# A change to a kernel

A Trainium2 kernel in raw Bass. Each change is traced through the code before it is run; then its result is given, and at the end why.

## The inputs

From the reference program:

~~~python
kernel_name = 'mk_metaformer_d1_conv_nchw256_r4_5e6be4'
~~~

The reference program's inputs, by name, type and shape:

~~~text
x: float32 [8, 64, 16, 16]
L0_conv_w_qkv: float32 [192, 64]
L0_conv_w_dw: float32 [192, 1, 5, 5]
L0_conv_w_pw: float32 [24, 8, 8]
L0_conv_w_proj: float32 [64, 128]
L0_conv_bn_gamma: float32 [64]
L0_conv_bn_beta: float32 [64]
L0_conv_bn_mean: float32 [64]
L0_conv_bn_var: float32 [64]
L0_ffn_Wg: float32 [64, 8]
L0_ffn_bg: float32 [8]
L0_ffn_W1: float32 [8, 64, 256]
L0_ffn_b1: float32 [8, 256]
L0_ffn_W2: float32 [8, 256, 64]
L0_ffn_b2: float32 [8, 64]
~~~

## The kernel

This version passes the check below. Parts that the changes do not touch are left out, as marked.

~~~python
from contextlib import ExitStack
import concourse.bass as bass
from concourse import mybir
import numpy as np
F32 = mybir.dt.float32
F32R = mybir.dt.float32r
ALU = mybir.AluOpType
ACT = mybir.ActivationFunctionType
AX = mybir.AxisListType
B, C, H, W = 8, 64, 16, 16
N = H * W
G, I = 24, 8
QKV = G * I
DY = DX = 5
PAD = DY // 2
HEADS = 16
HD = HEADS * I
HH = HD // 2
KW = HH + 1
NW = HD + HEADS
E, HID, KC = 8, 256, 2
PAIRS = B // 2
PARTS = 2
OF_PART = PAIRS // PARTS
TILES = 4
PT = TILES * 128
LN_C_EPS, LN_T_EPS, BN_EPS, ATT_EPS = 1e-6, 1e-5, 1e-5, 1e-15
C_HEAD = 0
C_PAR = C_HEAD + HEADS
C_IOTA = C_PAR + 2
C_END = C_IOTA + E
LOW = 64
SPAN = 11
BLOCK = 4
SHIFTS, FIRST_SHIFT, PADDED = 8, -2, 12
LATE_SIZE = 6400
def constants():
    c = np.zeros((128, C_END), np.float32)
    p = np.arange(128)
    c[:, C_HEAD:C_HEAD + HEADS] = (p // I)[:, None] == np.arange(HEADS)
    c[:, C_PAR:C_PAR + 2] = ((p // H) % 2)[:, None] == np.arange(2)
    c[:, C_IOTA:C_IOTA + E] = np.arange(E)
    s = np.zeros((DX, I, SPAN, I), np.float32)
    for dx in range(DX):
        for i in range(I):
            s[dx, i, dx + 3, i] = 1
    return c, s.reshape(DX * I, SPAN * I)
def build(nc, x, w_qkv, w_dw, w_pw, w_proj, vectors, wg, w1, b1, w2, b2, consts, select, out):
    ctx = ExitStack()
    with ctx:
        def sb(name, shape, dt=F32):
            return ctx.enter_context(nc.sbuf_tensor(name, shape, dt))
        def sem(name):
            return ctx.enter_context(nc.semaphore(name))
        X = sb("X", [128, 4 * N])
        CEN = sb("CEN", [128, 128])
        IDT = sb("IDT", [128, 128])
        CST = sb("CST", [128, C_END])
        SEL = sb("SEL", [DX * I, SPAN * I])
        WD = sb("WD", [DX * I, G * DY])
        PW = sb("PW", [128, G, I])
        WQ = sb("WQ", [128, QKV])
        WQC = sb("WQC", [128, QKV])
        WARM = sb("WARM", [128, 128])
        WP = sb("WP", [128, C])
        VEC = sb("VEC", [128, 4 * C + E])
        WG = sb("WG", [128, E])
        W1 = sb("W1", [128, E * HID])
        B1 = sb("B1", [128, E * KC])
        W2 = sb("W2", [128, E * KC, C])
        B2 = sb("B2", [128, E])
        INV = sb("INV", [128, 2, C])
        BIAS = sb("BIAS", [128, C])
        HALF = sb("HALF", [128, C])
        EULER = sb("EULER", [128, 16])
        EPS1 = sb("EPS1", [128, 1])
        WPS = sb("WPS", [128, 2, C])
        WPM = sb("WPM", [128, 1])
        WGS = sb("WGS", [128, 2, E], F32R)
        WT = sb("WT", [2 * OF_PART * E, PARTS, N])
        W1H, W1L = sb("W1H", [128, E * HID], F32R), sb("W1L", [128, E * HID], F32R)
        PWQ = sb("PWQ", [128, 3, 2, I])
        RS = sb("RS", [128, SHIFTS, 2 * 3 * DY])
        BANDS = sb("BANDS", [128, 3 * 2 * DY, PADDED * I])
        LATE = sb("LATE", [128, LATE_SIZE])
        XP = sb("XP", [128, 4 * N])
        WY = sb("WY", [128, 4, N])
        STATS = sb("STATS", [128, 16, 6])
        VAR1 = sb("VAR1", [128, 4, 16])
        DEV1 = sb("DEV1", [128, 16])
        NWT = sb("NWT", [128, 3, 16])
        R1 = sb("R1", [128, 8, 2])
        MS = sb("MS", [128, 16, 3 * HD])
        MSQ = sb("MSQ", [128, PAIRS, 3, 8, BLOCK, I])
        HEADWISE = sb("HEADWISE", [128, 2, 3 * 8 * 128])
        QP = HEADWISE[:, 0, :].rearrange("p (q g t) -> p q g t", q=3, g=2)
        CV = HEADWISE[:, 1, :].rearrange("p (n r t) -> p n r t", n=3, r=4)
        XB = sb("XB", [128, 2, 16, C])
        XBM = sb("XBM", [128, 16])
        SQ2 = sb("SQ2", [128, 2, TILES, C + 1])
        KR = sb("KR", [128, PAIRS, 4, HD])
        VM = sb("VM", [128, PAIRS, 2, 4, 2, KW])
        KV = sb("KV", [128, 2, 2, NW])
        DEN = sb("DEN", [128, 2, TILES, HEADS])
        SM = sb("SM", [128, PAIRS, 2, TILES])
        XS = sb("XS", [128, PAIRS, PT], F32R)
        PLACE = sb("PLACE", [128, 16, E], mybir.dt.uint32)
        GAP = sb("GAP", [128, 5, 16])
        WDN = sb("WDN", [128, 2, PAIRS, 2, E])
        taken = [0]
        def late(*dims):
            first = taken[0]
            taken[0] += int(np.prod(dims))
            assert taken[0] <= LATE_SIZE
            names = " ".join("abcde"[:len(dims)])
            return LATE[:, first:taken[0]].rearrange(f"p ({names}) -> p {names}", **dict(zip("abcde", dims)))
        HRING, IN_MS = 16, 12
        over = HEADWISE[:, :, :].rearrange("p k t -> p (k t)")
        hidden_more = over[:, 0:(HRING - IN_MS) * PT].rearrange("p (a b) -> p a b", b=PT)
        WB = over[:, (HRING - IN_MS) * PT:(HRING - IN_MS) * PT + 2 * E * N].rearrange("p (a b c) -> p a b c", a=2, b=E)
        QT = late(2, 2, N)
        ATT = late(2, TILES, HD)
        ATTT = late(2, PT)
        X2 = late(8, 2, C)
        XC2 = late(2, TILES, C)
        XHL = late(2, TILES, 2, C)
        LOGITS = late(16, E)
        LARGEST = late(16, E)
        ONEHOT = late(2, 16, E)
        def hidden(n):
            slot = n % HRING
            return MS[:, :, :].rearrange("p j c -> p (j c)")[:, PT * slot:PT * slot + PT] if slot < IN_MS \
                else hidden_more[:, slot - IN_MS, :]
        WH = W1[:, 0:2 * PT].rearrange("p (k t) -> p k t", k=2)
        outs = XP[:, :].rearrange("p (s n) -> p s n", s=PAIRS)
        PAR = CST[:, C_PAR:C_PAR + 2]
        PS = ctx.enter_context(nc.psum_tensor("PS", [128, 8, 512], F32))
        SOFTMAX_PARTS = slice(0, OF_PART * TILES), slice(OF_PART * TILES, PAIRS * TILES)
        STATS_BANKS, WQC_BANK, WARM_BANK = (0, 1, 6, 2), 7, 7
        WARM_UPS, TILE_BANKS = 3, (7, 5)
        RS_BANK = 3
        XT_BANKS = (3, 4)
        QKV_BANKS = (0, 1), (2, 6), (3, 4), (5, 7)
        TURNED_BANKS = (0, 1), (2, 6), (3, 4)
        CONV_BANKS = (5, 7, 0, 1), (2, 6, 3, 4), (5, 7, 0, 1)
        BACK_BANKS = (5, 7), (2, 6), (3, 4)
        CHAIN_BANK = (6, 0, 2, 4)
        H_FEW, H_MANY, FEW = (6, 7), (0, 1, 6, 7), 6
        Y_BANKS, LAST_Y_BANKS = (2, 3, 4), (2, 3, 4, 5, 6, 7, 0, 1)
        TOKEN_BANK = 5
        GATE_BANKS = 1, 4
        QUAD = 4
        WEIGHTED, ADDED_BY_POOL = 6, 4
# ... lines 154 to 159 left out
        pads_set = sem("pads_set")
        pwq_made, zeros_set = sem("pwq_made"), sem("zeros_set")
        rs_ready, rs_copied = sem("rs_ready"), sem("rs_copied")
        tokens_up, stats_done = sem("tokens_up"), sem("stats_done")
        wqc_ready, wqc_copied = sem("wqc_ready"), sem("wqc_copied")
# ... lines 165 to 171 left out
        bn_guarded, inv_ready, wps_ready = sem("bn_guarded"), sem("inv_ready"), sem("wps_ready")
        w_high, w_low = sem("w_high"), sem("w_low")
        ones_set, k_ready, v_more = sem("ones_set"), sem("k_ready"), sem("v_more")
        sq2_wanted, sq2_ready = sem("sq2_wanted"), sem("sq2_ready")
# ... lines 176 to 179 left out
        A_KV, A_NUM, A_ATTT, A_XT = 1, 2, 3, 4
        B_QT, B_NUM, B_PROJ = 1, 2, 3
# ... lines 182 to 189 left out
        def in_token_order(k, first, last):
            pixels = slice(first, last)
            return (XP[:, 512 * k:512 * k + 512].rearrange("p (r q t) -> p r q t", q=4, r=4)[:, pixels],
                    X[:, 512 * k:512 * k + 512].rearrange("p (t q r) -> p r q t", q=4, r=4)[:, pixels])
        def pixel(j, rows):
            return XP[rows, 128 * j:128 * j + 128]
        def qkv_heads(j, h):
            pair, xr = divmod(j, 4)
            return (MSQ[:, 2 * h + pair, :, :, xr, :].rearrange("p q h i -> p h q i"),
                    PS[:, QKV_BANKS[j // 2][h], QKV * (j % 2):QKV * (j % 2) + QKV]
                    .rearrange("p (h q i) -> p h q i", q=3, i=I))
        def first_half(s, q):
            return MSQ[:, s, q].rearrange("p h x i -> p x h i")
        def h_bank(n):
            return H_FEW[n % 2] if n < FEW else H_MANY[(n - FEW) % 4]
        def h_before(n):
            return max((m for m in range(n) if h_bank(m) == h_bank(n)), default=None)
        def both_halves(n, k):
            return PS[:, BACK_BANKS[n][k], :].rearrange("p (f x c) -> p f x c", f=2, x=4)
        def second_half(n, s):
            half, k = divmod(s, 2)
            return both_halves(n, k)[:, half]
        def masked_v(s, b):
            return (VM[:, s, 0, :, b, 0:HH].rearrange("p x (h i) -> p x h i", h=8), first_half(s, 2), PAR[:, b:b + 1])
        def y_part(s, e):
            bank, at = (LAST_Y_BANKS[min(e, WEIGHTED)], 0) if s == PAIRS - 1 else (Y_BANKS[(E * s + e) // 2 % 3], N * (e % 2))
            return bank, at, at + N
        def band_factors(q, g):
            return (BANDS[:, DY * (2 * q + g):DY * (2 * q + g) + DY, 2 * I:2 * I + SHIFTS * I]
                    .rearrange("p d (x o) -> p d x o", o=I),
                    RS[:, :, 3 * DY * g + DY * q:3 * DY * g + DY * q + DY].rearrange("p x d -> p d x").unsqueeze(3)
                    .broadcast_to([128, DY, SHIFTS, I]),
                    PWQ[:, q, g, :].unsqueeze(1).unsqueeze(1).broadcast_to([128, DY, SHIFTS, I]))
        spread = nc.dram_tensor("spread_dram", (PAIRS, 2 * E, N), F32, kind="Internal").ap()
        block = ctx.enter_context(nc.Block())
        @block.sync
        def _(sp):
# ... lines 227 to 235 left out
            for h in range(2):
                sp.dma_start(WG[C * h:C * h + C, :], wg).then_inc(w1_in, 16)
                sp.dma_start(W1[C * h:C * h + C, :].rearrange("c (e n) -> c e n", e=E),
                             w1.rearrange("e c n -> c e n")).then_inc(w1_in, 16)
            sp.dma_start(W2[:, :, :].rearrange("p k c -> p (k c)"), w2).then_inc(w2_in, 16)
            sp.dma_start(B1[:, :], b1).then_inc(b1_in, 16)
            for h in range(2):
                sp.dma_start(B2[C * h:C * h + C, :], b2).then_inc(b2_in, 16)
            def write_weights(part):
                sp.wait_ge(wt_read, part + 1)
                sp.dma_start(spread[OF_PART * part:OF_PART * (part + 1)].rearrange("s r n -> (s r) n"),
                             WT[:, part, :]).then_inc(wt_out, 16)
                sp.wait_ge(wt_out, 16 * (part + 1))
            def spread_weights(s):
                if s >= 2:
                    sp.wait_ge(y_read, E * (s - 1))
                parts = ((0, 1), (1, 2), (2, 4)) if s == 0 else ((0, 2), (2, 4))
                for first, last in parts:
                    for b in range(2):
                        i = sp.dma_start(WB[C * b:C * b + C, s % 2, 2 * first:2 * last, :],
                                         spread[s, E * b + 2 * first:E * b + 2 * last, :].unsqueeze(0)
                                         .broadcast_to([C, 2 * (last - first), N]))
                        i.then_inc(wb_in[s % 2][first], 16)
            def spread_over_hidden():
                sp.wait_ge(w_low, 3)
                for k in range(2):
                    sp.dma_start(WH[:, k, :].rearrange("p (b n) -> p b n", b=2),
                                 spread[PAIRS - 1].rearrange("(b e) n -> e b n", b=2)[WEIGHTED + k].unsqueeze(0)
                                 .broadcast_to([128, 2, N])).then_inc(wh_in, 16)
            def store(s):
                sp.wait_ge(out_ready, s + 1)
                sp.dma_start(out[2 * s:2 * s + 2].rearrange("b c y x -> (b c) (y x)"), outs[:, s, :]).then_inc(stored, 16)
# ... lines 268 to 280 left out
        def _(pool):
            pool.memset(WARM[:, :], 0.0).then_inc(warm_set, 1)
            pool.memset(IDT[:, :], 1.0).then_inc(ones_made, 1)
            pool.wait_ge(ones_made, 1)
# ... lines 285 to 287 left out
            pool.wait_ge(ones_made, 2)
            for h in range(2):
                same = slice(C * h, C * h + C)
                pool.memset(CEN[same, same], -1.0 / C).then_inc(ones_made, 1)
            pool.wait_ge(ones_made, 4)
            pool.affine_select(out=CEN[:, :], in_=CEN[:, :], pattern=[[1, 128]], compare_op=ALU.not_equal,
                               fill=1.0 - 1.0 / C, base=0, channel_multiplier=-1).then_inc(centre_made, 1)
            pool.memset(EPS1[:, :], LN_C_EPS).then_inc(pads_set, 1)
            pool.memset(HALF[:, :], -0.5).then_inc(pads_set, 1)
            pool.memset(EULER[:, :], float(np.e)).then_inc(pads_set, 1)
            pool.memset(SQ2[:, :, :, C:C + 1], LN_T_EPS).then_inc(pads_set, 1)
            pool.memset(KV[:, :, :, :], 0.0).then_inc(pads_set, 1)
            pool.memset(BANDS[:, :, 0:2 * I], 0.0).then_inc(zeros_set, 1)
            pool.memset(BANDS[:, :, (PADDED - 2) * I:PADDED * I], 0.0).then_inc(zeros_set, 1)
            pool.wait_ge(pads_set, 5)
            for k in range(2):
                pool.wait_ge(x_in[k], 16)
                pool.tensor_copy(*in_token_order(k, 2 - k, 3 - k)).then_inc(xp_p, 1)
            pool.wait_ge(cst_in, 16)
            pool.tensor_copy(VM[:, :, :, :, :, HH].rearrange("p s h r b -> p (s h r) b"),
                             PAR.unsqueeze(1).broadcast_to([128, 8 * PAIRS, 2])).then_inc(ones_set, 1)
            pool.wait_ge(pw_in, 16)
            pool.wait_ge(ones_set, 1)
            for r in range(4):
                rows = slice(32 * r, 32 * r + 32)
                pool.tensor_copy(PWQ[rows, :, :, :], PW[rows].rearrange("p (g r q) o -> p r q g o", g=2, r=4)[:, r])\
                    .then_inc(pwq_made, 1)
            pool.wait_ge(pwq_made, 4)
            pool.wait_ge(rs_copied, 1)
            for n in range(3):
                for g in range(2):
# ... lines 319 to 329 left out
            def deviation(s):
                pool.wait_ge(v2_ready, s + 1)
                pool.tensor_tensor(SM[:, s, 1, :], SM[:, s, 0, :], HALF[:, 0:TILES], ALU.pow).then_inc(r2_ready, 1)
            def exponential(part):
                tiles = SOFTMAX_PARTS[part]
                pool.wait_ge(gap_ready, part + 1)
                pool.tensor_tensor(GAP[:, 1, tiles], EULER[:, tiles], GAP[:, 0, tiles], ALU.pow).then_inc(exp_ready, 1)
            deviation(0)
# ... lines 338 to 350 left out
        def _(act):
# ... lines 352 to 358 left out
            def scale_qkv(j, h):
                act.wait_ge(qkv_ready, j // 2 + 1)
                to, of = qkv_heads(j, h)
                act.activation(to, of, ACT.Copy, scale=R1[:, j, h:h + 1]).then_inc(scaled_s, 1)
            def copy_rs():
                act.wait_ge(rs_ready, 1)
                act.activation(RS[:, :, :].rearrange("p x d -> p (x d)"), PS[:, RS_BANK, 0:SHIFTS * 2 * 3 * DY], ACT.Copy)\
                    .then_inc(rs_copied, 1)
# ... lines 367 to 375 left out
            def fill_qp(n):
                act.wait_ge(heads_turned, 2 * n + 2)
                act.activation(QP[:, 2 - n, 1, :], PS[:, TURNED_BANKS[n][1], :], ACT.Copy).then_inc(qp_s, 1)
            def take_conv(n):
                for r in (2, 3):
                    act.wait_ge(conv_ready, 4 * n + r + 1)
                    act.activation(CV[:, n, r, :], PS[:, CONV_BANKS[n][r], 0:256], ACT.Copy).then_inc(cv_s, 1)
            def split_high():
                act.preload_act_table(ACT.Gelu)
                act.wait_ge(w1_in, 64)
                act.activation(W1H[:, :], W1[:, :], ACT.Copy).then_inc(w_high, 1)
                act.activation(WGS[:, 0, :], WG[:, :], ACT.Copy).then_inc(w_high, 1)
            def first_heads(s):
                act.activation(KR[:, s, :, 0:HH].rearrange("p x (h i) -> p x h i", h=8), first_half(s, 1), ACT.Relu)\
                    .then_inc(k_ready, 1)
                for b in range(2):
                    to, of, one = masked_v(s, b)
                    act.activation(to, of, ACT.Copy, scale=one)
            def second_k(k):
                act.wait_ge(back_turned, 2 + k + 1)
                act.activation(KR[:, :, :, HH:HD].rearrange("p (f k) x c -> p k f x c", k=2)[:, k], both_halves(1, k),
                               ACT.Relu).then_inc(k_ready, 1)
# ... lines 398 to 403 left out
            for s in range(3):
                first_heads(s)
            take_conv(0)
            first_heads(3)
            split_high()
            take_conv(1)
            for k in range(2):
                second_k(k)
            take_conv(2)
            def relu_qt(s):
                act.wait_ge(b_filled[s], B_QT)
                if s >= 2:
                    act.wait_ge(b_filled[s - 2], B_NUM)
                for b in range(2):
                    i = act.activation(
                        QT[:, s % 2, b, :].rearrange("p (y q r) -> p r q y", q=4, r=4),
                        PS[:, CHAIN_BANK[s] + 1, :].rearrange("p (r q b y) -> p b r q y", r=4, q=4, b=2)[:, b],
                        ACT.Relu)
                i.then_inc(b_read[s], 1)
            def copy_attt(s):
                act.wait_ge(a_filled[s], A_ATTT)
                if s >= 2:
                    act.wait_ge(b_filled[s - 2], B_PROJ)
                act.activation(ATTT[:, s % 2, :], PS[:, CHAIN_BANK[s], :], ACT.Copy).then_inc(a_read[s], 1)
            def square_xc(s):
                act.wait_ge(sq2_wanted, s + 1)
                if s >= 2:
                    act.wait_ge(v2_ready, s - 1)
                act.activation(SQ2[:, s % 2, :, 0:C], XC2[:, s % 2], ACT.Square, scale=C ** -0.5).then_inc(sq2_ready, 1)
            def copy_xs(s):
                act.wait_ge(a_filled[s], A_XT)
                act.activation(XS[:, s, :], PS[:, CHAIN_BANK[s], :], ACT.Copy).then_inc(a_read[s], 1)
            def read_tokens(s):
                act.wait_ge(turned, s + 1)
                if s % OF_PART == 0:
                    act.activation(WT[:, s // OF_PART, :], PS[0:2 * OF_PART * E, TOKEN_BANK, N:2 * N], ACT.Copy)\
                        .then_inc(wt_read, 1)
                act.activation(outs[:, s, :], PS[:, TOKEN_BANK, 0:N], ACT.Copy).then_inc(tokens_read, 1)
            def gelu(s, e):
                for k in range(KC * e, KC * e + KC):
                    n = KC * E * s + k
                    act.wait_ge(h_ready, n + 1)
                    if n >= HRING:
                        act.wait_ge(w2_done, (n - HRING) // KC + 1)
                    act.activation(hidden(n), PS[:, h_bank(n), :], ACT.Gelu, bias=B1[:, k:k + 1]).then_inc(gelu_done, 1)
            act.wait_ge(b1_in, 16)
            def second_q(s):
                act.wait_ge(back_turned, 4 + s % 2 + 1)
                act.activation(MS[:, 4 * s:4 * s + 4, HH:HD], second_half(2, s), ACT.Copy).then_inc(q_s, 1)
# ... lines 453 to 489 left out
        def _(dve):
            chain = [0]
            def link(i):
                chain[0] += 1
                i.then_inc(v_chain, 1)
                dve.wait_ge(v_chain, chain[0])
            def order_tokens(k):
                dve.wait_ge(x_in[k], 16)
                dve.tensor_copy(*in_token_order(k, 0, 2 - k)).then_inc(xp_v, 1)
            def statistics(k):
                for jp in (2 * k, 2 * k + 1):
                    dve.wait_ge(tokens_up, jp + 1)
                    for n in range(4):
                        i = dve.bn_stats(STATS[:, 4 * jp + n, :], PS[:, STATS_BANKS[jp], C * n:C * n + C])
                i.then_inc(stats_done, 1)
# ... lines 505 to 508 left out
            dve.wait_ge(stats_done, 2)
            dve.tensor_tensor(VAR1[:, 0, :], STATS[:, :, 1], STATS[:, :, 4], ALU.subtract)
            link(dve.tensor_tensor(VAR1[:, 1, :], STATS[:, :, 2], STATS[:, :, 5], ALU.add))
            link(dve.scalar_tensor_tensor(out=VAR1[:, 2, :], in0=VAR1[:, 0, :], scalar=0.25, in1=VAR1[:, 0, :],
# ... lines 513 to 525 left out
            def scale_qkv(j):
                dve.wait_ge(qkv_ready, j // 2 + 1)
                to, of = qkv_heads(j, 0)
                dve.tensor_scalar(to, of, R1[:, j, 0:1], None, ALU.mult).then_inc(scaled_v, 1)
            for j in range(8):
                scale_qkv(j)
            def fill_qp(n):
                dve.wait_ge(heads_turned, 2 * n + 1)
                dve.tensor_copy(QP[:, 2 - n, 0, :], PS[:, TURNED_BANKS[n][0], :]).then_inc(qp_v, 1)
            def take_conv(n):
                for r in (0, 1):
                    dve.wait_ge(conv_ready, 4 * n + r + 1)
                    dve.tensor_copy(CV[:, n, r, :], PS[:, CONV_BANKS[n][r], 0:256]).then_inc(cv_v, 1)
            def second_v(k):
                dve.wait_ge(back_turned, k + 1)
                for b in range(2):
                    dve.tensor_scalar(VM[:, :, 1, :, b, 0:HH].rearrange("p (f k) x c -> p k f x c", k=2)[:, k],
                                      both_halves(0, k), PAR[:, b:b + 1], None, ALU.mult).then_inc(v_more, 1)
            def second_q(s):
                dve.wait_ge(back_turned, 4 + s % 2 + 1)
                dve.tensor_copy(MS[:, 4 * s:4 * s + 4, HH:HD], second_half(2, s)).then_inc(q_v, 1)
            def normalisation():
                dve.wait_ge(inv_ready, 2)
                dve.wait_ge(vec_in, 16)
                dve.wait_ge(wp_in, 16)
                link(dve.tensor_tensor(INV[:, 0, :], INV[:, 1, :], VEC[:, 0:C], ALU.mult))
                link(dve.tensor_tensor(BIAS[:, :], VEC[:, 2 * C:3 * C], INV[:, 0, :], ALU.mult))
                link(dve.tensor_tensor(BIAS[:, :], VEC[:, C:2 * C], BIAS[:, :], ALU.subtract))
                link(dve.tensor_tensor(WPS[:, 0, :], WP[:, :], INV[:, 0, :], ALU.mult))
                link(dve.tensor_reduce(WPM[:, :], WPS[:, 0, :], AX.X, ALU.add))
                dve.scalar_tensor_tensor(out=WPS[:, 1, :], in0=WPM[:, :].broadcast_to([128, C]), scalar=-1.0 / C,
                                         in1=WPS[:, 0, :], op0=ALU.mult, op1=ALU.add).then_inc(wps_ready, 1)
            def residual():
                for k in range(2):
                    dve.wait_ge(xt_ready, k + 1)
                    i = dve.tensor_tensor(
                        XB[:, 0, :, :].rearrange("p (h t) c -> p t h c", h=2)[:, 4 * k:4 * k + 4],
                        PS[:, XT_BANKS[k], :].rearrange("p (t h c) -> p t h c", t=4, h=2),
                        BIAS[:, :].unsqueeze(1).unsqueeze(1).broadcast_to([128, 4, 2, C]), ALU.add)
                    i.then_inc(xb_ready, 1)
            def centred_residual():
                dve.wait_ge(xb_ready, 2)
                link(dve.tensor_reduce(XBM[:, :], XB[:, 0, :, :], AX.X, ALU.add))
                link(dve.scalar_tensor_tensor(out=XB[:, 1, :, :], in0=XBM[:, :].unsqueeze(2).broadcast_to([128, 16, C]),
                                              scalar=-1.0 / C, in1=XB[:, 0, :, :], op0=ALU.mult, op1=ALU.add))
            fill_qp(0)
            fill_qp(1)
            fill_qp(2)
            dve.wait_ge(cst_in, 16)
            take_conv(0)
            for k in range(2):
                second_v(k)
            normalisation()
            take_conv(1)
            residual()
            take_conv(2)
            def read_kv(s):
                dve.wait_ge(a_filled[s], A_KV)
                if s >= 2:
                    dve.wait_ge(b_filled[s - 2], B_NUM)
                kv = PS[:, CHAIN_BANK[s], 0:2 * KW].rearrange("p (b v) -> p b v", b=2)
                own = CST[:, C_HEAD:C_HEAD + HEADS].unsqueeze(1)
                for half in range(2):
                    rows, heads = slice(HH * half, HH * half + HH), slice(8 * half, 8 * half + 8)
                    dve.tensor_tensor(KV[rows, s % 2, :, rows].rearrange("p b (h v) -> p b h v", v=I),
                                      kv[rows, :, 0:HH].rearrange("p b (h v) -> p b h v", v=I),
                                      own[rows, :, heads].unsqueeze(3).broadcast_to([HH, 2, 8, I]), ALU.mult)
                dve.tensor_tensor(KV[:, s % 2, :, HD:NW], kv[:, :, HH:KW].broadcast_to([128, 2, HEADS]),
                                  own.broadcast_to([128, 2, HEADS]), ALU.mult).then_inc(a_read[s], 1)
            def attend(s):
                dve.wait_ge(a_filled[s], A_NUM)
                dve.wait_ge(b_filled[s], B_NUM)
                nd = PS[:, CHAIN_BANK[s]:CHAIN_BANK[s] + 2, 0:2 * NW].rearrange("p k (t v) -> p k t v", t=2)
                link(dve.tensor_scalar(DEN[:, 0, :, :].rearrange("p (k t) h -> p k t h", k=2), nd[:, :, :, HD:NW],
                                       ATT_EPS, None, ALU.add))
                link(dve.reciprocal(DEN[:, 1, :, :].rearrange("p t h -> p (t h)"),
                                    DEN[:, 0, :, :].rearrange("p t h -> p (t h)")))
                if s >= 2:
                    dve.wait_ge(a_filled[s - 2], A_ATTT)
                for k, read in enumerate((a_read[s], b_read[s])):
                    dve.tensor_tensor(
                        ATT[:, s % 2, 2 * k:2 * k + 2, :].rearrange("p t (h v) -> p t h v", v=I),
                        nd[:, k, :, 0:HD].rearrange("p t (h v) -> p t h v", v=I),
                        DEN[:, 1, 2 * k:2 * k + 2, :].unsqueeze(3).broadcast_to([128, 2, HEADS, I]), ALU.mult)\
                        .then_inc(read, 1)
            def projected(s):
                return PS[:, CHAIN_BANK[s] + 1, :].rearrange("p (t k c) -> p k t c", t=TILES, k=2)
            def centre(s):
                dve.wait_ge(b_filled[s], B_PROJ)
                if s >= 2:
                    dve.wait_ge(xh_ready, s - 1)
                dve.tensor_tensor(XC2[:, s % 2], projected(s)[:, 1], XB[:, 1, TILES * s:TILES * s + TILES, :], ALU.add)\
                    .then_inc(sq2_wanted, 1)
            def whole(s):
                dve.tensor_tensor(X2[:, 2 * s:2 * s + 2].rearrange("p h b c -> p b h c"),
                                  projected(s)[:, 0].rearrange("p (b h) c -> p b h c", b=2),
                                  XB[:, 0, TILES * s:TILES * s + TILES, :].rearrange("p (b h) c -> p b h c", b=2),
                                  ALU.add).then_inc(b_read[s], 1)
            def variance(s):
                dve.wait_ge(sq2_ready, s + 1)
                dve.tensor_reduce(SM[:, s, 0, :], SQ2[:, s % 2], AX.X, ALU.add).then_inc(v2_ready, 1)
            def scale(s):
                dve.wait_ge(r2_ready, s + 1)
                dve.wait_ge(sq2_wanted, s + 1)
                if s >= 2:
                    dve.wait_ge(a_filled[s - 2], A_XT)
                dve.tensor_tensor(XHL[:, s % 2, :, 0, :].bitcast(F32R), XC2[:, s % 2],
                                  SM[:, s, 1, :].unsqueeze(2).broadcast_to([128, TILES, C]), ALU.mult).then_inc(hi_ready, 1)
            def low(s):
                dve.wait_ge(hi_ready, s + 1)
                for t in range(TILES):
                    i = dve.scalar_tensor_tensor(out=XHL[:, s % 2, t, 1, :].bitcast(F32R), in0=XC2[:, s % 2, t],
                                                 scalar=SM[:, s, 1, t:t + 1], in1=XHL[:, s % 2, t, 0, :],
                                                 op0=ALU.mult, op1=ALU.subtract)
                i.then_inc(xh_ready, 1)
            def read_gates(part):
                tiles = SOFTMAX_PARTS[part]
                count = tiles.stop - tiles.start
                dve.wait_ge(gate_ready, part + 1)
                logits = LOGITS[:, tiles, :]
                of = PS[:, GATE_BANKS[part], 0:2 * E * count].rearrange("p (t k e) -> p k t e", k=2, e=E)
                link(dve.tensor_tensor(logits, of[:, 0], VEC[:, 4 * C:4 * C + E].unsqueeze(1)
                                       .broadcast_to([128, count, E]), ALU.add))
                dve.tensor_tensor(logits, of[:, 1], logits, ALU.add).then_inc(gate_read, 1)
                dve.wait_ge(gate_read, part + 1)
            def gaps(part):
                tiles = SOFTMAX_PARTS[part]
                for t in range(tiles.start, tiles.stop):
                    i = dve.max(LARGEST[:, t, :], LOGITS[:, t, :])
                link(i)
                dve.tensor_tensor(GAP[:, 0, tiles], LARGEST[:, tiles, 1], LARGEST[:, tiles, 0],
                                  ALU.subtract).then_inc(gap_ready, 1)
            def places(part):
                tiles = SOFTMAX_PARTS[part]
                for t in range(tiles.start, tiles.stop):
                    i = dve.max_index(PLACE[:, t, :], LARGEST[:, t, :], LOGITS[:, t, :])
                link(i)
                for k in range(2):
                    shape = [128, tiles.stop - tiles.start, E]
                    i = dve.tensor_tensor(ONEHOT[:, k, tiles, :], CST[:, C_IOTA:C_IOTA + E].unsqueeze(1).broadcast_to(shape),
                                          PLACE[:, tiles, k:k + 1].broadcast_to(shape), ALU.is_equal)
                link(i)
            def softmax(part):
                tiles, pairs = SOFTMAX_PARTS[part], slice(OF_PART * part, OF_PART * (part + 1))
                O1, O2 = ONEHOT[:, 0, tiles], ONEHOT[:, 1, tiles]
                ex, dn, q1, q2 = (GAP[:, k, tiles] for k in (1, 2, 3, 4))
                def wide(v):
                    return v.unsqueeze(2).broadcast_to([128, tiles.stop - tiles.start, E])
                dve.wait_ge(exp_ready, part + 1)
                link(dve.tensor_scalar(dn, ex, 1.0, None, ALU.add))
                link(dve.reciprocal(q1, dn))
# ... lines 677 to 683 left out
            def combine(s, ep):
# ... lines 685 to 693 left out
                def weigh(e):
                    bank, at, end = y_part(s, e)
                    dve.scalar_tensor_tensor(out=WY[:, e % 4, :], in0=PS[:, bank, at:end],
                                             scalar=B2[:, e:e + 1], in1=WB[:, s % 2, e, :], op0=ALU.add, op1=ALU.mult)\
                        .then_inc(y_read, 1)
                def add_up(e):
                    dve.wait_ge(y_read, E * s + e + 1)
                    i = dve.tensor_tensor(outs[:, s, :], outs[:, s, :], WY[:, e % 4, :], ALU.add)
                    if e == E - 1:
                        i.then_inc(out_ready, 1)
                    else:
                        link(i)
# ... lines 706 to 710 left out
            def weigh_hidden(e):
                dve.wait_ge(wh_in, 32)
                for k in range(KC):
                    n = KC * (E * (PAIRS - 1) + e) + k
                    dve.wait_ge(gelu_done, n + 1)
                    i = dve.tensor_tensor(hidden(n), hidden(n), WH[:, e - WEIGHTED, :], ALU.mult)
                i.then_inc(weighted, 1)
            def add_biases():
                s = PAIRS - 1
                dve.wait_ge(tokens_read, PAIRS)
                for first in (0, 2):
                    dve.wait_ge(wb_in[s % 2][first], 32 * (s // 2 + 1))
                for e in range(WEIGHTED, E):
                    i = dve.scalar_tensor_tensor(out=outs[:, s, :], in0=WB[:, s % 2, e, :], scalar=B2[:, e:e + 1],
                                                 in1=outs[:, s, :], op0=ALU.mult, op1=ALU.add)
                    if e == E - 1:
                        i.then_inc(biased, 1)
                    else:
                        link(i)
            def weigh_last(e):
                s = PAIRS - 1
                dve.wait_ge(w2_done, E * s + e + 1)
                if e == 0:
                    dve.wait_ge(out_ready, s)
                if e >= 4:
                    dve.wait_ge(added, e - 3)
                bank, at, end = y_part(s, e)
                dve.scalar_tensor_tensor(out=WY[:, e % 4, :], in0=PS[:, bank, at:end],
                                         scalar=B2[:, e:e + 1], in1=WB[:, s % 2, e, :], op0=ALU.add, op1=ALU.mult)\
                    .then_inc(y_read, 1)
            def finish():
                s = PAIRS - 1
                dve.wait_ge(added, ADDED_BY_POOL)
                for e in range(ADDED_BY_POOL, WEIGHTED):
                    dve.wait_ge(y_read, E * s + e + 1)
                    link(dve.tensor_tensor(outs[:, s, :], outs[:, s, :], WY[:, e % 4, :], ALU.add))
                dve.wait_ge(w2_done, E * PAIRS)
                bank, at, end = y_part(s, WEIGHTED)
                dve.tensor_tensor(outs[:, s, :], PS[:, bank, at:end], outs[:, s, :], ALU.add).then_inc(out_ready, 1)
            def split_low(part):
                cols = slice(E * HID // 2 * part, E * HID // 2 * (part + 1))
                dve.tensor_tensor(W1L[:, cols], W1[:, cols], W1H[:, cols].bitcast(F32), ALU.subtract).then_inc(w_low, 1)
            second_q(1)
            second_q(3)
            dve.wait_ge(w_high, 2)
            split_low(0)
            read_kv(0)
            centred_residual()
            split_low(1)
            dve.tensor_tensor(WGS[:, 1, :], WG[:, :], WGS[:, 0, :].bitcast(F32), ALU.subtract).then_inc(w_low, 1)
            read_kv(1)
            attend(0)
            read_kv(2)
            attend(1)
            centre(0)
            whole(0)
            variance(0)
            attend(2)
            read_kv(3)
            scale(0)
            low(0)
            centre(1)
# ... lines 773 to 800 left out
            add_biases()
            weigh_hidden(WEIGHTED)
            weigh_last(0)
            weigh_hidden(WEIGHTED + 1)
            for e in range(1, WEIGHTED):
                weigh_last(e)
            finish()
        @block.tensor
        def _(pe):
            def mm(bank, cols, lhsT, rhs, start, stop, parts=128):
                return pe.matmul(PS[0:parts, bank, cols[0]:cols[1]], lhsT, rhs, start=start, stop=stop)
            pe.wait_ge(warm_set, 1)
            def warm_up(count):
                for _ in range(count):
                    mm(WARM_BANK, (0, 128), WARM[:, :], WARM[:, :], True, True)
            def warm_up_tiles(height, columns):
                for row in range(128 // height):
                    for col in range(4):
                        strip = slice(height * row, height * row + height)
                        pe.matmul(PS[32 * col:32 * col + 32, TILE_BANKS[row % 2], 0:columns], WARM[strip, 0:32],
                                  WARM[strip, 0:128] if columns == 128 else
                                  WARM[strip, :].unsqueeze(1).broadcast_to([height, columns // 128, 128]),
                                  start=True, stop=True)
            warm_up(WARM_UPS)
            warm_up_tiles(64, 512)
            def turn_tokens(k):
                pe.wait_ge(xp_v, k + 1)
                for j in range(4 * k, 4 * k + 4):
                    if j % 4 == 2 - k:
                        pe.wait_ge(xp_p, k + 1)
                    if j % 4 == 3 - k:
                        pe.wait_ge(xp_s, k + 1)
                    i = pe.transpose(PS[:, STATS_BANKS[j // 2], 128 * (j % 2):128 * (j % 2) + 128],
                                     pixel(j, slice(0, 128)), IDT[:, :])
                    if j % 2 == 1:
                        i.then_inc(tokens_up, 1)
            def centre_weights():
                pe.wait_ge(centre_made, 1)
                pe.wait_ge(wq_in, 32)
                mm(WQC_BANK, (0, QKV), CEN[:, :], WQ[:, :], True, True).then_inc(wqc_ready, 1)
            def rs():
                pe.wait_ge(sel_in, 16)
                pe.wait_ge(dw_in, 16)
                for n in range(SHIFTS):
                    for r in range(4):
                        at = 2 * 3 * DY * n
                        i = pe.matmul(PS[32 * r:32 * r + 32, RS_BANK, at:at + 2 * 3 * DY].rearrange("p (g d) -> p g d", g=2),
                                      SEL[:, I * (SHIFTS - 1 - n):I * (SHIFTS - 1 - n) + BLOCK * I],
                                      WD[:, :].rearrange("k (g r d) -> k r g d", g=2, r=4)[:, r], start=True, stop=True)
                i.then_inc(rs_ready, 1)
            def qkv(jp):
                for j in (2 * jp, 2 * jp + 1):
                    for h in (0, 1) if j % 2 == 0 else (1, 0):
                        rows = slice(C * h, C * h + C)
                        i = mm(QKV_BANKS[jp][h], (QKV * (j % 2), QKV * (j % 2) + QKV),
                               pixel(j, rows), WQC[rows, :], True, True)
                i.then_inc(qkv_ready, 1)
            pe.wait_ge(ident_made, 1)
            turn_tokens(0)
            warm_up(1)
            turn_tokens(1)
            centre_weights()
            rs()
            pe.wait_ge(wqc_copied, 1)
            pe.wait_ge(stats_done, 2)
            qkv(0)
            qkv(1)
            pe.wait_ge(rs_copied, 1)
            qkv(2)
            qkv(3)
            def turn_heads(n, pairs, last):
                for g in range(2):
                    for s in pairs:
                        i = pe.transpose(PS[:, TURNED_BANKS[n][g], 128 * s:128 * s + 128],
                                         MSQ[:, s, 2 - n, 4 * g:4 * g + 4].rearrange("p h x i -> p (h x i)"), IDT[:, :])
                    if last:
                        i.then_inc(heads_turned, 1)
            def turn_back(n):
                pe.wait_ge(cv_v, 2 * n + 2)
                pe.wait_ge(cv_s, 2 * n + 2)
                for k in range(2):
                    for r in range(4):
                        i = pe.transpose(PS[:, BACK_BANKS[n][k], :]
                                         .rearrange("p (x g r o) -> p r g x o", x=8, g=2, r=4)[:, r],
                                         CV[:, n, r, 128 * k:128 * k + 128], IDT[:, :])
                    i.then_inc(back_turned, 1)
            def turn_input():
                for t in range(8):
                    i = pe.transpose(PS[:, XT_BANKS[t // 4], 128 * (t % 4):128 * (t % 4) + 128],
                                     X[:, 128 * t:128 * t + 128], IDT[:, :])
                    if t % 4 == 3:
                        i.then_inc(xt_ready, 1)
            TAPS = [(off, dy) for dy in (PAD, 0, 1, 3, 4) for off in (0, 1, -1)]
            def conv(n, between):
                q = 2 - n
                pe.wait_ge(band_p, 2 * n + 2)
                pe.wait_ge(zeros_set, 2)
                for m, (off, dy) in enumerate(TAPS):
                    if m in between:
# ... lines 900 to 902 left out
                    for r in range(4):
                        rows = slice(32 * r, 32 * r + 32)
                        for c in range(4):
                            g, half = divmod(c, 2)
                            at = BLOCK * I * (1 - off)
                            i = pe.matmul(
                                PS[32 * c:32 * c + 32, CONV_BANKS[n][r], 0:256]
                                .rearrange("p (s t y) -> p s t y", s=2, t=8)[:, :, 2 * t0:2 * t1, y0:y1],
                                BANDS[rows, DY * (2 * q + g) + dy, at:at + BLOCK * I],
                                QP[rows, q, g, :].rearrange("p (s t y) -> p s t y", s=4, t=8)
                                [:, 2 * half:2 * half + 2, 2 * (t0 + off):2 * (t1 + off), y0 + dy - PAD:y1 + dy - PAD],
# ... lines 914 to 921 left out
            pe.wait_ge(scaled_s, 8)
            turn_heads(0, (1, 3), True)
            turn_heads(1, (1, 3), True)
            turn_heads(2, range(PAIRS), True)
            pe.wait_ge(qp_v, 1)
            pe.wait_ge(qp_s, 1)
# ... lines 928 to 931 left out
            def turn_k_and_input():
                turn_back(1)
                turn_input()
            pe.wait_ge(v_more, 4)
            conv(2, {6: turn_k_and_input})
            def kv(s):
                pe.wait_ge(k_ready, PAIRS + 2)
                pe.wait_ge(v_more, 4)
                pe.wait_ge(ones_set, 1)
                for r in range(4):
                    for half in (0, 1) if r % 2 == 0 else (1, 0):
                        rows = slice(HH * half, HH * half + HH)
                        i = pe.matmul(PS[rows, CHAIN_BANK[s], 0:2 * KW], KR[:, s, r, rows],
                                      VM[:, s, half, r].rearrange("p b v -> p (b v)"), start=r == 0, stop=r == 3)
                i.then_inc(a_filled[s], 1)
            def qt(s):
                pe.wait_ge(q_first, PAIRS)
                pe.wait_ge(q_v if s % 2 else q_s, s // 2 + 1)
                for r in range(4):
                    i = pe.transpose(PS[:, CHAIN_BANK[s] + 1, 128 * r:128 * r + 128], MS[:, 4 * s + r, 0:HD], IDT[:, :])
                i.then_inc(b_filled[s], 1)
            def num(s):
                pe.wait_ge(a_read[s], A_KV)
                pe.wait_ge(b_read[s], B_QT)
                for t in range(TILES):
                    i = mm(CHAIN_BANK[s] + t // 2, (NW * (t % 2), NW * (t % 2) + NW),
                           QT[:, s % 2, t // 2, 128 * (t % 2):128 * (t % 2) + 128], KV[:, s % 2, t // 2, :], True, True)
                    if t == 1:
                        i.then_inc(a_filled[s], 1)
                i.then_inc(b_filled[s], 1)
            def attt(s):
                pe.wait_ge(a_read[s], A_NUM)
                pe.wait_ge(b_read[s], B_NUM)
                for t in range(TILES):
                    i = pe.transpose(PS[:, CHAIN_BANK[s], 128 * t:128 * t + 128], ATT[:, s % 2, t, :], IDT[:, :])
                i.then_inc(a_filled[s], 1)
            def proj(s):
                pe.wait_ge(a_read[s], A_ATTT)
                pe.wait_ge(wps_ready, 1)
                for t in range(TILES):
                    i = mm(CHAIN_BANK[s] + 1, (128 * t, 128 * t + 128), ATTT[:, s % 2, 128 * t:128 * t + 128],
                           WPS[:, :, :].rearrange("p k c -> p (k c)"), True, True)
                i.then_inc(b_filled[s], 1)
            def xt(s):
                pe.wait_ge(xh_ready, s + 1)
                for t in range(TILES):
                    i = pe.transpose(PS[:, CHAIN_BANK[s], 128 * t:128 * t + 128],
                                     XHL[:, s % 2, t].rearrange("p k c -> p (k c)"), IDT[:, :])
                i.then_inc(a_filled[s], 1)
            def gate(part):
                pairs = range(OF_PART * part, OF_PART * (part + 1))
                for s in pairs:
                    pe.wait_ge(a_read[s], A_XT)
                pe.wait_ge(w_low, 3)
                if part == 0:
                    pe.wait_ge(b_read[1], B_PROJ)
# ... lines 988 to 1007 left out
            def first_layer(s, e):
                pe.wait_ge(a_read[s], A_XT)
                if s == e == 0:
                    pe.wait_ge(b_read[0], B_PROJ)
                    pe.wait_ge(w_low, 3)
                for k in range(KC * e, KC * e + KC):
                    n = KC * E * s + k
# ... lines 1015 to 1023 left out
            def second_layer(s, e):
                pe.wait_ge(gelu_done, KC * (E * s + e) + KC)
                bank, at, end = y_part(s, e)
                if s == PAIRS - 1:
                    if bank in Y_BANKS:
                        pe.wait_ge(y_read, E * s - 4 + 2 * Y_BANKS.index(bank))
                    elif bank == TOKEN_BANK:
                        pe.wait_ge(tokens_read, PAIRS)
                    else:
                        pe.wait_ge(gelu_done, KC * E * PAIRS - 4 + LAST_Y_BANKS.index(bank) - 4 + 1)
                elif E * s + e >= 6:
                    pe.wait_ge(y_read, E * s + 2 * (e // 2) - 4)
# ... lines 1036 to 1115 left out
def kernel(x, L0_conv_w_qkv, L0_conv_w_dw, L0_conv_w_pw, L0_conv_w_proj, L0_conv_bn_gamma, L0_conv_bn_beta,
# ... lines 1117 to 1119 left out
    def a(v):
        return np.asarray(v)
# ... lines 1122 to 1141 left out
    args = [nc.dram_tensor(k, v.shape, mybir.dt.from_np(v.dtype), kind="ExternalInput").ap() for k, v in arrays.items()]
    args.append(nc.dram_tensor("out_0_dram", (B, C, H, W), F32, kind="ExternalOutput").ap())
# ... lines 1144 to 1147 left out
~~~

## The check

Each version is built for the chip and then run in the instruction-level simulator with its race detector on. The run must end, and the outputs must be finite and agree with the reference within bounds. A version can fail by a data race, a semaphore race, a deadlock, NaN or inf, wrong values, a read of memory that it has not written, or a refusal by the build. The simulator fills memory that was never written with NaN and refuses most reads of bytes that still belong to an earlier tile.

## Change 1, to the kernel above

~~~diff
--- before.py
+++ after.py
@@ -137,7 +137,7 @@
         PS = ctx.enter_context(nc.psum_tensor("PS", [128, 8, 512], F32))
         SOFTMAX_PARTS = slice(0, OF_PART * TILES), slice(OF_PART * TILES, PAIRS * TILES)
         STATS_BANKS, WQC_BANK, WARM_BANK = (0, 1, 6, 2), 7, 7
-        WARM_UPS, TILE_BANKS = 3, (7, 5)
+        WARM_UPS, WARM_UPS_BEFORE_QKV, TILE_BANKS = 3, 6, (7, 5)
         RS_BANK = 3
         XT_BANKS = (3, 4)
         QKV_BANKS = (0, 1), (2, 6), (3, 4), (5, 7)
@@ -297,12 +297,12 @@
             pool.memset(EULER[:, :], float(np.e)).then_inc(pads_set, 1)
             pool.memset(SQ2[:, :, :, C:C + 1], LN_T_EPS).then_inc(pads_set, 1)
             pool.memset(KV[:, :, :, :], 0.0).then_inc(pads_set, 1)
-            pool.memset(BANDS[:, :, 0:2 * I], 0.0).then_inc(zeros_set, 1)
-            pool.memset(BANDS[:, :, (PADDED - 2) * I:PADDED * I], 0.0).then_inc(zeros_set, 1)
             pool.wait_ge(pads_set, 5)
             for k in range(2):
                 pool.wait_ge(x_in[k], 16)
                 pool.tensor_copy(*in_token_order(k, 2 - k, 3 - k)).then_inc(xp_p, 1)
+            pool.memset(BANDS[:, :, 0:2 * I], 0.0).then_inc(zeros_set, 1)
+            pool.memset(BANDS[:, :, (PADDED - 2) * I:PADDED * I], 0.0).then_inc(zeros_set, 1)
             pool.wait_ge(cst_in, 16)
             pool.tensor_copy(VM[:, :, :, :, :, HH].rearrange("p s h r b -> p (s h r) b"),
                              PAR.unsqueeze(1).broadcast_to([128, 8 * PAIRS, 2])).then_inc(ones_set, 1)
@@ -536,6 +536,9 @@
                 for r in (0, 1):
                     dve.wait_ge(conv_ready, 4 * n + r + 1)
                     dve.tensor_copy(CV[:, n, r, :], PS[:, CONV_BANKS[n][r], 0:256]).then_inc(cv_v, 1)
+            def split_low(part):
+                cols = slice(E * HID // 2 * part, E * HID // 2 * (part + 1))
+                dve.tensor_tensor(W1L[:, cols], W1[:, cols], W1H[:, cols].bitcast(F32), ALU.subtract).then_inc(w_low, 1)
             def second_v(k):
                 dve.wait_ge(back_turned, k + 1)
                 for b in range(2):
@@ -575,8 +578,12 @@
             take_conv(0)
             for k in range(2):
                 second_v(k)
+            dve.wait_ge(w_high, 2)
+            split_low(0)
+            split_low(1)
+            dve.tensor_tensor(WGS[:, 1, :], WG[:, :], WGS[:, 0, :].bitcast(F32), ALU.subtract).then_inc(w_low, 1)
+            take_conv(1)
             normalisation()
-            take_conv(1)
             residual()
             take_conv(2)
             def read_kv(s):
@@ -747,17 +754,10 @@
                 dve.wait_ge(w2_done, E * PAIRS)
                 bank, at, end = y_part(s, WEIGHTED)
                 dve.tensor_tensor(outs[:, s, :], PS[:, bank, at:end], outs[:, s, :], ALU.add).then_inc(out_ready, 1)
-            def split_low(part):
-                cols = slice(E * HID // 2 * part, E * HID // 2 * (part + 1))
-                dve.tensor_tensor(W1L[:, cols], W1[:, cols], W1H[:, cols].bitcast(F32), ALU.subtract).then_inc(w_low, 1)
             second_q(1)
             second_q(3)
-            dve.wait_ge(w_high, 2)
-            split_low(0)
             read_kv(0)
             centred_residual()
-            split_low(1)
-            dve.tensor_tensor(WGS[:, 1, :], WG[:, :], WGS[:, 0, :].bitcast(F32), ALU.subtract).then_inc(w_low, 1)
             read_kv(1)
             attend(0)
             read_kv(2)
@@ -810,9 +810,9 @@
             def mm(bank, cols, lhsT, rhs, start, stop, parts=128):
                 return pe.matmul(PS[0:parts, bank, cols[0]:cols[1]], lhsT, rhs, start=start, stop=stop)
             pe.wait_ge(warm_set, 1)
-            def warm_up(count):
+            def warm_up(count, bank):
                 for _ in range(count):
-                    mm(WARM_BANK, (0, 128), WARM[:, :], WARM[:, :], True, True)
+                    mm(bank, (0, 128), WARM[:, :], WARM[:, :], True, True)
             def warm_up_tiles(height, columns):
                 for row in range(128 // height):
                     for col in range(4):
@@ -821,7 +821,7 @@
                                   WARM[strip, 0:128] if columns == 128 else
                                   WARM[strip, :].unsqueeze(1).broadcast_to([height, columns // 128, 128]),
                                   start=True, stop=True)
-            warm_up(WARM_UPS)
+            warm_up(WARM_UPS, WARM_BANK)
             warm_up_tiles(64, 512)
             def turn_tokens(k):
                 pe.wait_ge(xp_v, k + 1)
@@ -857,10 +857,11 @@
                 i.then_inc(qkv_ready, 1)
             pe.wait_ge(ident_made, 1)
             turn_tokens(0)
-            warm_up(1)
+            warm_up(1, WARM_BANK)
             turn_tokens(1)
             centre_weights()
             rs()
+            warm_up(WARM_UPS_BEFORE_QKV, TILE_BANKS[1])
             pe.wait_ge(wqc_copied, 1)
             pe.wait_ge(stats_done, 2)
             qkv(0)
~~~

### Trace

1. Hunks in order.
   - Constants: adds `WARM_UPS_BEFORE_QKV = 6`.
   - Pool: the two `BANDS` edge memsets (`zeros_set`) move behind the two `xp_p` copies.
   - DVE definitions: `split_low` is defined earlier.
   - DVE order: the wait on `w_high`, both `split_low` calls and the `WGS[:, 1, :]` subtraction (`w_low`) move between `second_v` and `take_conv(1)`. `normalisation()` moves behind `take_conv(1)`.
   - DVE later: the old definition, wait and calls go.
   - PE: `warm_up` takes a bank; six new matmuls go into bank 5, columns 0:128, between `rs()` and the wait on `wqc_copied`.

2. Pool memsets. Does `pads_set` still reach 5? EPS1, HALF, EULER, SQ2 and KV give exactly 5; the moved memsets count on `zeros_set`. The edges are columns 0:16 and 80:96, while `band_factors` writes 16:80, so the band products never touch them. The reader is `conv`, with `pe.wait_ge(zeros_set, 2)`, which still needs both increments. Between the old and new places Pool waits only on `x_in`, which DMAs raise. Nothing printed wants the zeros sooner.

3. Moved split: are its inputs written? ACT runs `act.wait_ge(w1_in, 64)`, covering two WG and two W1 DMAs at 16 each, then writes W1H and `WGS[:, 0, :]`, each raising `w_high`. `dve.wait_ge(w_high, 2)` moved with its block and still precedes `split_low(0)`. Columns are 0:1024 for part 0 and 1024:2048 for part 1, so all of W1L is covered. W1L and WGS are tensors of their own, not views of LATE or HEADWISE, so earlier writing overlaps nothing.

4. `w_low`: three increments, two splits and one for WGS, as before. `gate` and `first_layer` wait for 3. `spread_over_hidden` overwrites `W1[:, 0:2*PT]` through WH; its `sp.wait_ge(w_low, 3)` needs every one of the three, so both W1 reads by DVE are finished, and ACT's read was finished before `w_high`.

5. Can the earlier wait on `w_high` close a cycle? ACT order is `take_conv(0)`, `first_heads(3)`, `split_high`, `take_conv(1)`. Reaching `split_high` takes `conv_ready` 3 and 4 and the DMAs; it does not ask for `take_conv(1)` on DVE. DVE has already issued `take_conv(0)` and both `second_v` calls, so `cv_v` reaches 2 and `v_more` reaches 4, and PE's `pe.wait_ge(v_more, 4)` before `conv(2)` can pass. PE first needs `cv_v` 4 in `turn_back(1)` inside `conv(2)`; DVE gets there once ACT has split. The chain runs one way. The lines of ACT before its first heads are left out, but they stand ahead of the old order too.

6. `normalisation` after `take_conv(1)`: who needs it? `residual` reads BIAS and still comes later; each BIAS write goes through `link`, which waits for completion. `proj` waits for `wps_ready`. `take_conv(1)` reads neither. `residual` needs `xt_ready`, which comes after `turn_back(1)`, hence after `cv_v` 4; that is now issued before `normalisation`. The maker of `inv_ready` is left out; no printed line ties it to this order. `link` counts in program order, so `v_chain` targets follow the new order.

7. Removed DVE block: does `read_kv(0)` or `centred_residual` lose a wait? `read_kv` has its own `a_filled[s]` wait, `centred_residual` its own `xb_ready` wait. The dropped `w_high` wait served only the splits.

8. New matmuls in bank 5. WARM is zeroed, and `pe.wait_ge(warm_set, 1)` comes before every warm-up. Banks in use around then: STATS 0, 1, 6, 2; WQC 7; RS 3. No printed ScalarE or VectorE line reads bank 5 before the results of `qkv(3)`, whose banks are (5, 7). The Trainium skill's PSUM page says different engines collide on a bank and quadrant, and also row tiles of TensorE. The earlier 64-row tile into bank 5 is separated by transposes and others; a 128-row matmul uses all row groups, so it is not itself a second row tile running beside one. The same page says matmuls start and complete in order. `qkv(3)` then overwrites with start set, so no zeros or bits carry over: its 192 columns per j are both written by `mm(..., True, True)`.

9. Names: all three printed `warm_up` calls carry a bank, and `split_low` is defined before its first call. Operand shapes match the old warm-up.

10. Weighing: no fault found. The riskiest access is the bank 5 write, closed by `QKV_BANKS[3]` being the first read use of that bank, behind `qkv_ready` 4 on the same PE queue. The forecast is that the version passes.

Verdict before the run: it passes the check (chance of passing: 90 in 100).

### Result

The version passed the check. It also gave the right result on a Trainium2 chip.

## Why change 1 passed

A near version failed with a data race:

~~~text
PsumBankConflict: PSUM bank conflict (core 0): PE WRITE(PS) and the earlier Activation READ(PS) both use PSUM bank 7, partitions 0-31, and nothing orders them: the earlier instruction is Activation instruction #5 and engine PE is only synchronized with Activation instructions through #4.
Prior Instruction I-193 : ACT Activation wait:S[wqc_ready]>=1 out=[dt.float32@WQC_set:[[192, 128], [1, 192]]] in=[dt.float32@PS_set+3584:[[4096, 128], [1, 192]], 0, 1, 0] func=ActivationFunctionType.Copy  update:S[wqc_copied]++1
[cut]
~~~

From that version to this one:

~~~diff
--- before.py
+++ after.py
@@ -138,5 +138,5 @@
         SOFTMAX_PARTS = slice(0, OF_PART * TILES), slice(OF_PART * TILES, PAIRS * TILES)
         STATS_BANKS, WQC_BANK, WARM_BANK = (0, 1, 6, 2), 7, 7
-        WARM_UPS, TILE_BANKS = 3, (7, 5)
+        WARM_UPS, WARM_UPS_BEFORE_QKV, TILE_BANKS = 3, 6, (7, 5)
         RS_BANK = 3
         XT_BANKS = (3, 4)
@@ -811,7 +811,7 @@
                 return pe.matmul(PS[0:parts, bank, cols[0]:cols[1]], lhsT, rhs, start=start, stop=stop)
             pe.wait_ge(warm_set, 1)
-            def warm_up(count):
+            def warm_up(count, bank):
                 for _ in range(count):
-                    mm(WARM_BANK, (0, 128), WARM[:, :], WARM[:, :], True, True)
+                    mm(bank, (0, 128), WARM[:, :], WARM[:, :], True, True)
             def warm_up_tiles(height, columns):
                 for row in range(128 // height):
@@ -822,5 +822,5 @@
                                   WARM[strip, :].unsqueeze(1).broadcast_to([height, columns // 128, 128]),
                                   start=True, stop=True)
-            warm_up(WARM_UPS)
+            warm_up(WARM_UPS, WARM_BANK)
             warm_up_tiles(64, 512)
             def turn_tokens(k):
@@ -858,9 +858,9 @@
             pe.wait_ge(ident_made, 1)
             turn_tokens(0)
-            warm_up(1)
+            warm_up(1, WARM_BANK)
             turn_tokens(1)
             centre_weights()
             rs()
-            warm_up(6)
+            warm_up(WARM_UPS_BEFORE_QKV, TILE_BANKS[1])
             pe.wait_ge(wqc_copied, 1)
             pe.wait_ge(stats_done, 2)
~~~

The weakest place is the six warm-up matmuls placed between `rs()` and `pe.wait_ge(wqc_copied, 1)`. At that point ScalarE may still be copying the centred weights out of `WQC_BANK`, which is bank 7.

The near version wrote `warm_up(6)` there, and its `warm_up` always used `WARM_BANK`, also 7. Its message names that pair: a PE write and the Activation read I-193. I-193 waits for `wqc_ready`, updates `wqc_copied` and reads `PS_set+3584`, and 3584 is 7 × 512. The PE instruction itself is cut off; it is likely the first of the six matmuls. The first printed wait that orders PE behind this copy, `pe.wait_ge(wqc_copied, 1)`, stands after them.

This version passes `TILE_BANKS[1]`, which is 5. No printed line of another engine reads bank 5 until `qkv(3)` has filled it, behind `qkv_ready` 4. The earlier writes to bank 5 come from PE itself. The single `warm_up(1, WARM_BANK)` stays in bank 7, but before `centre_weights()`, so before the copy's source exists.

The rule comes from the message, and the Trainium skill's PSUM page agrees: two engines on one bank and quadrant must be ordered. The near version on a chip: not run.

The trace in hindsight. Step 8 decided it: bank 5 has no printed reader before the results of `qkv(3)`. It did not state that bank 7 would race there, though it listed WQC in 7.

Step 2 is false in "Pool waits only on `x_in`": `pool.wait_ge(pads_set, 5)` also lies between the two places. The five memsets before it satisfy that wait.

Step 7 is false in "served only the splits": the `WGS[:, 1, :]` subtraction was also behind that wait, and it reads `WGS[:, 0, :]`, ACT's second `w_high` write.

Steps 5 and 6 left unseen lines open, ScalarE's earlier lines and the maker of `inv_ready`; the run ended without deadlock, which settles those doubts for this version.

To carry over. When filler matmuls are added before a wait, check that their PSUM bank is not one that another engine may still be reading until that very wait.
